# A change to a kernel

A Trainium2 kernel in raw Bass. Each change is traced through the code before it is run; then its result is given, and at the end why.

## The inputs

From the reference program:

~~~python
kernel_name = 'mk_seq_postln_d1_jaxref_r4_8f460c'
~~~

The reference program's inputs, by name, type and shape:

~~~text
L0_attn_x: float32 [1, 4096, 256]
L0_attn_Wd_q_w: float32 [256, 128]
L0_attn_Wd_q_b: float32 [128]
L0_attn_Wu_q_w: float32 [128, 256]
L0_attn_Wu_q_b: float32 [256]
L0_attn_Wq_r_w: float32 [128, 256]
L0_attn_Wq_r_b: float32 [256]
L0_attn_Wk_r_w: float32 [256, 256]
L0_attn_Wk_r_b: float32 [256]
L0_attn_Wd_kv_w: float32 [256, 128]
L0_attn_Wd_kv_b: float32 [128]
L0_attn_Wu_k_w: float32 [128, 256]
L0_attn_Wu_k_b: float32 [256]
L0_attn_Wu_v_w: float32 [128, 256]
L0_attn_Wu_v_b: float32 [256]
L0_attn_Wo_w: float32 [256, 256]
L0_attn_Wo_b: float32 [256]
L0_ffn_weight_int8: int8 [256, 256]
L0_ffn_weight_scale: float32 [256, 1]
L0_ffn_bias: float32 [256]
~~~

## The kernel

This version passes the check below. Parts that the changes do not touch are left out, as marked.

~~~python
import numpy as np
import concourse.bass as bass
from concourse import mybir
from contextlib import ExitStack
S = 4096
D = 256
DQ = 128
H = 16
HD = D // H
EPS = 1e-5
SCALE = 1.0 / float(np.sqrt(np.float32(H + DQ + DQ)))
CH = 512
NCH = S // CH
HALF = S // 2
TH = HALF // 128
NT = 2 * H
PAIRS = NT // 2
KT = S // 128
QB = HALF // CH
BATCHES1 = ((TH, 22), (22, 28), (28, KT))
BATCHES2 = ((0, 12), (12, 22), (22, KT))
UPPER = KT // 2
BY_VECTOR = (15, 30, 31)
# ... lines 24 to 30 stand in the diff
    low, high = ([kt for kt in half if kt not in by_vector(t)] for half in (range(UPPER), range(UPPER, KT)))
    both = min(len(low), len(high))
    blocks = [b for n in range(both) for j in range(QB) for b in ((low[n], j), (high[n], j))]
    return blocks + [(kt, j) for kt in low[both:] + high[both:] for j in range(QB)]
HEAD_BLOCKS = [head_blocks(t) for t in range(NT)]
GROUPS = [(t, blocks[n:n + SLOT]) for t, blocks in enumerate(HEAD_BLOCKS) for n in range(0, len(blocks), SLOT)]
STEPS_ALL = len(GROUPS)
HEAD_STEP = [next(g for g, (of, _) in enumerate(GROUPS) if of == t) for t in range(NT)] + [STEPS_ALL]
TILES = [(t, kt) for t in range(NT) for kt in by_vector(t)]
# ... lines 40 to 46 stand in the diff
BEHIND = 4
VECTOR_LATE = 4
URGENT = 4
def value_steps(t):
    length = HEAD_STEP[t + 1] - HEAD_STEP[t]
    steps = []
    for k in range(KT):
        s = HEAD_STEP[t] + LAG + k * length // KT
        s = max(s, steps[-1] + 1 if steps else 0)
        while s % SLOTS not in VALUE_PHASES:
# ... lines 57 to 64 left out
        first = TURN[t] + BEHIND if t else 0
# ... lines 66 to 77 left out
def value_bank(t):
    return BANKS[(t + 1) % 2]
# ... lines 80 to 82 left out
    at = [[] for _ in range(STEPS_ALL + 1)]
# ... lines 84 to 103 left out
    before = g - RING // SLOT
# ... lines 105 to 113 left out
HALF_CH = NCH // 2
DKV, DQ_, KR_, UK_, KHI, QR_, UQ_, QHI = range(8)
K_GROUPS, Q_GROUPS = (DKV, KR_, UK_, KHI), (DQ_, QR_, UQ_, QHI)
def make_products():
    order = [("p", c, e) for c in range(HALF_CH) for e in range(8)]
    late = range(HALF_CH, NCH)
# ... lines 120 to 126 left out
PRODUCTS = make_products()
DONE = {p: n + 1 for n, p in enumerate(PRODUCTS)}
EARLY_PRODUCTS = 8 * HALF_CH
LATE_BANKS = 5
PRODUCT_BANK = {p: n % 8 if n < EARLY_PRODUCTS else (n - EARLY_PRODUCTS) % LATE_BANKS for n, p in enumerate(PRODUCTS)}
BANK_BEFORE = {p: max((q for q in PRODUCTS[:n] if PRODUCT_BANK[q] == PRODUCT_BANK[p]), key=DONE.get, default=None)
               for n, p in enumerate(PRODUCTS)}
Q_LENGTH_BANKS, K_LENGTH_BANK, SMALL_BANK = (5, 6), 6, 7
PARTS = [(c, n) for c in range(HALF_CH) for n in "kq"] + [(c, "k") for c in range(HALF_CH, NCH)] \
    + [(c, "q") for c in range(HALF_CH, NCH)]
ROTATED = {p: 3 * (n + 1) for n, p in enumerate(PARTS)}
# ... lines 138 to 143 stand in the diff
        steps += [(name, c, n) for name in ("add", "high") for n in "kq"]
        steps += [("square", c, n) for n in "kq"] + [("low", c, n) for n in "kq"]
    for n in "kq":
        steps += [(name, c, n) for c in range(HALF_CH, NCH) for name in ("add", "high", "square", "low")]
    return steps
STEP = {p: n + 1 for n, p in enumerate(make_vector_steps())}
assert len(PROJECT_STEP) == TH and NORM_BLOCK + TH + 8 < QB * CYCLES
# ... lines 151 to 172 left out
MAGIC = 1.5 * 2.0 ** 23
# ... lines 174 to 176 left out
def build(nc, xT_d, x_d, w_d, bias_d, rows_d, tab_d, sel_d, ident_d, w8_d, out_d,
# ... lines 178 to 184 left out
    AX = mybir.AxisListType.X
    ds = bass.ds
    ctx = ExitStack()
    with ctx:
        def sb(name, shape, dt):
            return ctx.enter_context(nc.sbuf_tensor(name, shape, dt))
        def sem(name):
            return ctx.enter_context(nc.semaphore(name))
# ... lines 193 to 214 left out
        rows = sb("rows", [128, 4, D], fp32)
# ... lines 216 to 231 left out
        Vh = [sb(f"Vh{p}", [128, KT, 2 * HD], fp32) for p in range(2)]
        pool_a = sb("parts_or_sums", [128, 4 * 3 * CH], fp32)
        parts = {n: [pool_a[:, (2 * m + p) * 2 * CH:(2 * m + p + 1) * 2 * CH].bitcast(fp16)
                     .rearrange("p (a k c) -> p a k c", a=2, k=2) for p in range(2)] for m, n in enumerate("kq")}
        shift = pool_a[:, 8 * CH:9 * CH].bitcast(fp16).rearrange("p (h n) -> p h n", h=2)
        o_raw, turned, row_inv = (pool_a[:, n * CH:(n + 1) * CH] for n in range(3))
        o_norm = [pool_a[:, (3 + p) * CH:(4 + p) * CH] for p in range(2)]
        few = CH // 32
        sum_inv = sb("sum_inv", [128, few], fp32)
# ... lines 241 to 247 stand in the diff
        kmax_row = sb("kmax_row", [1, 32 + 128], fp32)
        gmax = sb("gmax", [128, H], fp32)
        grest = sb("grest", [H, 128], fp32)
        gpart = sb("gpart", [H, 3, 128], bf16)
        bn = sb("bn", [128, 32, 6], fp32)
        mv = sb("mv", [128, 32, 2], fp32)
        rstd = sb("rstd", [128, 32], fp32)
        nmr = sb("nmr", [128, 32], fp32)
        minus_half = sb("minus_half", [128, TH], fp32)
        arena = sb("arena", [128, 30 * 1024], fp32)
        def cut(at, shape, dt=fp32):
# ... lines 259 to 270 left out
        xT = [cut((10 + p) * K1, (2, CH)) for p in range(2)]
# ... lines 272 to 276 left out
        def ring(at, n=1):
# ... lines 278 to 281 left out
        bits = arena[:, 12 * K1:14 * K1]
        mantissa = arena[:, 14 * K1:16 * K1]
        power = arena[:, 16 * K1:18 * K1]
        poly = [arena[:, (18 + 2 * p) * K1:(20 + 2 * p) * K1] for p in range(2)]
        Y = cut(22 * K1, (KT, D))
        qf = arena[:, 8 * K1:16 * K1]
# ... lines 288 to 291 left out
        Q3 = cut(2 * K1, (HALF,), bf16)
        P3 = arena[:, 3 * K1:5 * K1]
        whole = cut(5 * K1, (2, CH))
        rest = cut(6 * K1, (2, CH))
        thirds = [cut(7 * K1 + n * CH, (2, CH), bf16) for n in range(3)]
# ... lines 297 to 303 stand in the diff
        s_w = sem("first_weights_in")
        s_w2 = sem("other_weights_in")
        s_c = sem("constants_in")
        s_x = [sem(f"x_chunk_in{p}") for p in range(2)]
        s_tab = [sem(f"tables_in{p}") for p in range(2)]
        s_mm = sem("projected")
# ... lines 310 to 318 left out
        s_const = sem("constants_made")
        s_row = sem("shift_row_made")
        s_rows_in = sem("shift_rows_in")
        s_scaled = sem("biases_scaled")
        s_bias = sem("biases_added")
        s_len = sem("squared_lengths")
        s_shift = sem("shifts_made")
        s_m = sem("shifts_out")
        s_vout = sem("values_out")
        s_v0 = sem("first_values")
# ... lines 329 to 331 left out
        s_range = sem("range_step")
        s_sums = sem("sums_begun")
# ... lines 334 to 347 left out
        e_fin = sem("first_tiles_normed_by_scalar")
        e_zv = sem("last_tiles_normed_by_vector")
        e_am = sem("row_abs_max")
        e_zb = sem("second_half_plus_bias")
        e_t1 = sem("abs_max_row")
# ... lines 353 to 359 stand in the diff
        e_ff = sem("ffn_product")
        e_y2 = sem("ffn_added")
# ... lines 362 to 368 left out
        class Attention:
            def __init__(self, tag):
                self.stack = [sem(f"{tag}stack_in{p}") for p in range(2)]
# ... lines 372 to 378 left out
                self.heads = [sem(f"{tag}heads_in{p}") for p in range(2)]
# ... lines 380 to 390 left out
        fast, full = Attention("a_"), Attention("f_")
        b_qk = sem("block_scores")
        b_bits = sem("block_bits")
        b_split = sem("bits_split")
        b_poly = sem("polynomial_step")
        b_exp = sem("vector_exps")
# ... lines 397 to 401 left out
        def load_stack(sp, s, t, par):
            h = t % H
            for half in range(2):
                low = 64 * half
# ... lines 406 to 413 left out
        def load_shift(sp, s, t, par):
            for half in range(2):
                sp.dma_start(Qst[par][64 * half + HK:64 * half + HK + 1, :], m_rows[ds(t, 1), :]).then_inc(s, 16)
# ... lines 417 to 420 left out
        def load_values(sp, s, t, par):
            sp.dma_start(Vh[par][:, :, 0:HD],
                         v_dram[ds(t % H, 1), :, :].rearrange("a p (t r) -> (a p) t r", r=HD)).then_inc(s, 16)
        def load_thirds(sp, s, t):
            h = t % H
            def head_rows(src, at, first, n, copies):
                part = src[first:first + n, ds(at, 1), :, :].rearrange("a h r c -> (a h) r c")
# ... lines 428 to 433 left out
        def store_head(sp, a, t, count, par):
            sp.wait_ge(a.norm, NORM0 + NSTEP * count + 5)
            for j in range(QB):
                sp.dma_start(o_rows[ds(t, 1), :, j * CH:(j + 1) * CH].rearrange("a r c -> (a r) c"),
                             o_norm[par][32 * j:32 * j + HD, :]).then_inc(a.out[par], 16)
        def attention_sync(sp, a, first, end):
            for t in range(first, end):
                par = t % 2
                sp.wait_ge(a.qk, QK0 + HEAD_STEP[t + 1])
                load_stack(sp, a.stack[par], t + 2, par)
# ... lines 444 to 452 stand in the diff
        EVERY, MOST = slice(0, 128), slice(0, 128 - 2 * HD)
        def last_heads(sp, a):
            for par in range(2):
                first = 128 - (2 - par) * HD
                sp.wait_ge(a.norm, NORM0 + NSTEP * (NT - 2 + par) + 5)
                for j in range(QB):
                    sp.dma_start(heads_out(1, 1, j * CH, CH, slice(first, first + HD)),
                                 o_norm[par][32 * j:32 * j + HD, :]).then_inc(a.last, 16)
        def attention_tensor(pe, a):
            def score_block(out, par, kt, j):
                low = 64 * (kt // UPPER)
                at = kt % UPPER * 128
                return nc.tensor.matmul(out, Kst[par][low:low + HK + 1, at:at + 128],
                                        Qst[par][low:low + HK + 1, j * CH:(j + 1) * CH], start=True, stop=True)
            def scores(g):
                t, blocks = GROUPS[g]
                if g == HEAD_STEP[t]:
                    pe.wait_ge(a.stack[t % 2], STACK_INC * (t // 2 + 1))
                for k, (kt, j) in enumerate(blocks):
                    last = score_block(bank(g % SLOTS * SLOT + k), t % 2, kt, j)
                last.then_inc(a.qk, 1)
# ... lines 474 to 479 stand in the diff
                    pe.wait_ge(p_added, c - PROJECT_CYCLE)
                if n - 1 in COPY_AFTER:
                    pe.wait_ge(a.norm, NORM0 + NSTEP * COPY_AFTER[n - 1] + 1)
                if n:
                    pe.wait_ge(b_bits, n)
                score_block(bank(block_bank(n)), t % 2, kt, j).then_inc(b_qk, 1)
            def values(t, kt):
# ... lines 487 to 492 stand in the diff
                        pe.wait_ge(s_ones, ONES_ALL)
                vector = kt in by_vector(t)
                if vector:
                    c = TILES.index((t, kt))
                    pe.wait_ge(b_exp, c + 1)
                for j in range(QB):
                    at = None if vector else PLACE[t, kt, j]
                    moving = poly[c % 2][:, j * CH:(j + 1) * CH] if vector else ring(at)
                    last = nc.tensor.matmul(bank(value_bank(t))[32 * j:32 * j + 32, :],
                                            Vh[t % 2][:, kt, :], moving, start=kt == first, stop=kt == last_kt)
                last.then_inc(a.pv, 1)
            def project_first(n):
                if n == 0:
                    pe.wait_ge(a.heads[0], 16 * 2)
                    pe.wait_ge(a.yb, KT)
                pe.wait_ge(b_bits, QB * (PROJECT_CYCLE + n + 1))
# ... lines 509 to 546 left out
        def serial_attention_tensor(pe, a):
            with pe.Fori(0, NT) as t:
                pe.wait_ge(a.stack[0], 7 * 16 * (t + 1))
# ... lines 550 to 564 left out
        def serial_attention_scalar(act, a):
            with act.Fori(0, NT) as t:
                for kt in range(KT):
                    act.wait_ge(a.qk, QK0 + KT * t + kt + 1)
                    act.wait_ge(a.pv, PV0 + KT * t + kt)
                    nc.scalar.activation(P3, bank(0, QB), ACT.Exp, scale=EXP_SCALE,
                                         bias=small[:, 8 + (kt in BY_VECTOR):9 + (kt in BY_VECTOR)]).then_inc(a.exp, 1)
# ... lines 572 to 575 left out
        def serial_attention_sync(sp, a):
            def one(t, par):
                sp.wait_ge(a.qk, QK0 + KT * t)
                load_thirds(sp, a.stack[0], t)
                sp.dma_start(Q3[KR:KM, :],
                             m3_rows[:, ds(t, 1), :].rearrange("a b c -> a (b c)")).then_inc(a.stack[0], 16)
                sp.wait_ge(a.pv, PV0 + KT * t)
                load_values(sp, a.vh[0], t, 0)
# ... lines 584 to 590 stand in the diff
                sp.wait_ge(a.out[par], 1 + 16 * QB * PAIRS)
            for k in range(2):
                sp.dma_start(heads_out(1, k, 0, HALF), o_dram[1, k * 128:(k + 1) * 128, :]).then_inc(a.heads[1], 16)
        def add_tiles(dve, a, n, b):
            y2 = Y[:, 2 * n:2 * n + 2, :]
            dve.wait_ge(a.proj, n + 1)
            nc.vector.tensor_tensor(y2, bank(b).rearrange("p (a b) -> p a b", a=2), y2, ALU.add).then_inc(a.added, 1)
# ... lines 598 to 600 left out
        def tile_stats(s, n):
            for t in (2 * n, 2 * n + 1):
                nc.vector.bn_stats(bn[:, t, :], Y[:, t, :]).then_inc(s, 1)
# ... lines 604 to 606 left out
        def stats(dve, a, tiles):
            for t in tiles:
                nc.vector.bn_stats(bn[:, t, :], Y[:, t, :]).then_inc(a.bn, 1)
# ... lines 610 to 612 left out
        def deviation(s, first, end):
            nc.scalar.activation(rstd[:, first:end], mv[:, first:end, 1], ACT.Sqrt, bias=small[:, 6:7]).then_inc(s, 1)
        def inverse(dve, s, count, first, end):
            nc.vector.reciprocal(rstd[:, first:end], rstd[:, first:end]).then_inc(s, 1)
            dve.wait_ge(s, count + 1)
            nc.vector.scalar_tensor_tensor(out=nmr[:, first:end], in0=mv[:, first:end, 0], scalar=-1.0,
                                           in1=rstd[:, first:end], op0=ALU.mult, op1=ALU.mult).then_inc(s, 1)
        def norm_by_vector(s, tiles):
            for t in tiles:
                nc.vector.tensor_scalar(Y[:, t, :], Y[:, t, :], rstd[:, t:t + 1], nmr[:, t:t + 1],
                                        ALU.mult, ALU.add).then_inc(s, 1)
        def norm_by_scalar(s, tiles):
            for t in tiles:
                nc.scalar.activation(Y[:, t, :], Y[:, t, :], ACT.Identity, bias=nmr[:, t:t + 1],
                                     scale=rstd[:, t:t + 1]).then_inc(s, 1)
        def largest(s, q):
            nc.vector.tensor_reduce(absmax[:, q:q + 1], Y[:, 8 * q:8 * q + 8, :].rearrange("p t n -> p (t n)"),
                                    AX, ALU.max, apply_absolute_value=True).then_inc(s, 1)
        def add_out_bias(s):
            for t in range(KT):
                nc.gpsimd.tensor_tensor(Y[:, t, :], Y[:, t, :], bo, ALU.add).then_inc(s, 1)
# ... lines 634 to 646 stand in the diff
                if ring_need(g) > waited:
                    waited = ring_need(g)
                    act.wait_ge(a.pv, PV0 + waited)
                act.wait_ge(a.qk, QK0 + g + 1)
                k, at = len(blocks), g * SLOT % RING
                if at == RING_A and g < RING:
                    act.wait_ge(s_m, 16 * 2 * HALF_CH)
                    act.wait_ge(a.stack[1], STACK_INC)
# ... lines 655 to 662 left out
        def norm_rest(dve, a, count, i, par):
# ... lines 664 to 672 left out
            dve.wait_ge(a.out[par], 1 + 16 * QB * i)
            dve.wait_ge(a.norm, base + 4)
            nc.vector.tensor_tensor(o_norm[par], o_raw, row_inv, ALU.mult).then_inc(a.norm, 1)
            nc.vector.scalar_tensor_tensor(out=sums_ok[:, :], in0=sums, scalar=sum_low,
                                           in1=sums_ok[:, :], op0=ALU.is_ge, op1=ALU.mult).then_inc(a.norm, 1)
            dve.wait_ge(a.norm, base + 6)
            nc.vector.scalar_tensor_tensor(out=sums_ok[:, :], in0=sums, scalar=SUM_HIGH,
                                           in1=sums_ok[:, :], op0=ALU.is_le, op1=ALU.mult).then_inc(a.norm, 1)
# ... lines 681 to 693 left out
        def poly_step(dve, a, c, j):
            t = poly[c % 2]
            if j == 0:
                dve.wait_ge(b_split, 2 * (c + 1))
                if c >= 2:
                    dve.wait_ge(a.pv, PV0 + VALUE_COUNT[TILES[c - 2]])
                nc.vector.scalar_tensor_tensor(out=t, in0=mantissa, scalar=POLY[3], in1=mantissa,
                                               op0=ALU.add, op1=ALU.mult).then_inc(b_poly, 1)
            else:
# ... lines 703 to 706 left out
                last.then_inc(b_exp if j == 3 else b_poly, 1)
        def attention_vector(dve, a, hooks):
            for c in range(CYCLES):
                for j in range(QB):
                    n = QB * c + j
                    if j == 0 and c:
                        dve.wait_ge(b_split, 2 * c)
# ... lines 714 to 725 left out
            for j in range(QB):
                poly_step(dve, a, CYCLES - 1, j)
            norm_copy(dve, a, NT - 1, value_bank(NT - 1))
            norm_rest(dve, a, NT - 1, (NT - 1) // 2, (NT - 1) % 2)
# ... lines 730 to 747 stand in the diff
            sp.dma_start(ident[:, :], ident_d).then_inc(s_c, 16)
            sp.dma_start(w8[:, :, :], w8_d).then_inc(s_c, 16)
# ... lines 750 to 755 left out
            def store_parts(c, n):
                sp.wait_ge(s_dve, STEP["low", c, n])
                half, at = divmod(c, HALF_CH)
                for part in range(2):
                    dst = k_dram[part, :, c * CH:(c + 1) * CH] if n == "k" else q_dram[part, half, :, at * CH:(at + 1) * CH]
                    sp.dma_start(chunk_of(dst), parts[n][c % 2][:, part, :, :]).then_inc(s_parts[n][c % 2], 16)
            def store_whole(c, n):
# ... lines 763 to 772 stand in the diff
                sp.wait_ge(s_shift, half + 1)
# ... lines 774 to 801 stand in the diff
            sp.wait_ge(s_ev, len(PRODUCTS))
            sp.dma_start(v_dram.rearrange("h p n -> p h n"), V.rearrange("p h t r -> p h (t r)")).then_inc(s_vout, 16)
            sp.wait_ge(s_m, 16 * 2 * HALF_CH)
            for par in range(2):
                sp.wait_ge(s_parts["q"][par], 32 * HALF_CH)
                for n in "kq":
                    sp.wait_ge(s_whole[n][par], 16 * HALF_CH)
            sp.wait_ge(s_vout, 16)
# ... lines 810 to 819 stand in the diff
            bad = sp.value_load(flag[0:1, 0:1], min_val=0, max_val=1)
            with sp.If(bad == 1):
                for half in range(2):
                    for cc in range(NCH // 2):
                        for m, n in enumerate("kq"):
                            at = NCH * half + 2 * cc + m
                            c = NCH // 2 * half + cc
# ... lines 827 to 833 left out
                            for part in range(3):
# ... lines 835 to 838 left out
                                sp.dma_start(dst.rearrange("(k p) c -> p k c", k=2), thirds[part]).then_inc(t_out, 16)
                sp.wait_ge(t_out, 1 + 48 * 2 * NCH)
# ... lines 841 to 846 left out
                sp.wait_ge(g_out, 1 + 16 * NT)
                sp.wait_ge(t_rows, 1)
                sp.wait_ge(e_fin, 12)
                sp.wait_ge(e_zv, 4)
                sp.wait_ge(fast.zb, TH)
                sp.dma_start(Y, x_d.rearrange("(t p) n -> p t n", p=128)).then_inc(full.y, 16)
                serial_attention_sync(sp, full)
                sp.wait_ge(full.heads[1], 16 * 2)
# ... lines 855 to 866 left out
        def _(pe):
# ... lines 868 to 870 left out
            def product(p):
                kind, c, e = p
                b = PRODUCT_BANK[p]
                if kind == "v":
# ... lines 875 to 879 left out
                    last.then_inc(s_mm, 1)
                    return
                load = load_of(c, "q" if e in Q_GROUPS else "k")
# ... lines 883 to 894 left out
                if BANK_BEFORE[p] is not None:
                    pe.wait_ge(s_ev, DONE[BANK_BEFORE[p]])
                if e in (DKV, DQ_):
                    pe.wait_ge(s_x[load % 2], 16 * (load // 2 + 1))
                if e in (UK_, KHI):
                    pe.wait_ge(s_w2, 16)
                    pe.wait_ge(s_ev, DONE["p", c, DKV])
                if e in (QR_, UQ_, QHI):
                    pe.wait_ge(s_sum, 1)
                    pe.wait_ge(s_ev, DONE["p", c, DQ_])
                for k, (l, r) in enumerate(zip(lhsT, rhs)):
                    last = nc.tensor.matmul(bank(b), l, r, start=k == 0, stop=k == len(lhsT) - 1)
                last.then_inc(s_mm, 1)
            def lengths(n, half, b):
                pe.wait_ge(s_dve, STEP["square", HALF_CH * half + HALF_CH - 1, n])
                for k in range(2):
                    for c in range(HALF_CH):
                        at = half * HALF + c * CH
                        last = nc.tensor.matmul(PS[32 * c:32 * c + 32, b * CH:(b + 1) * CH], sel[:, k, :],
                                                sq[n][:, k, at:at + CH], start=k == 0, stop=k == 1)
# ... lines 915 to 923 stand in the diff
                    pe.wait_ge(s_ev, in_bank(Q_LENGTH_BANKS[0]))
                    lengths("q", 0, Q_LENGTH_BANKS[0])
# ... lines 926 to 957 stand in the diff
                if t % 2 == 1:
                    last.then_inc(fast.proj, 1)
            pe.wait_ge(fast.added, TH // 2 + 1)
            pe.wait_ge(s_bad, 2)
            nc.tensor.matmul(PS[0:1, 0:1], small[:, 1:2], ones[:, 0:1], start=True, stop=True).then_inc(s_count, 1)
            pe.wait_ge(s_flag, 1)
            bad = pe.value_load(flag[0:1, 0:1], min_val=0, max_val=1)
            with pe.If(bad == 1):
                with pe.Fori(0, NT) as t:
                    pe.wait_ge(g_in, 6 * 16 * (t + 1))
                    pe.wait_ge(g_m, 1 + 4 * t)
                    for qt in range(HALF // 128):
                        pe.wait_ge(g_red, 1 + HALF // 128 * t + qt)
# ... lines 971 to 974 left out
                    pe.wait_ge(g_red, 1 + HALF // 128 * (t + 1))
                    nc.tensor.transpose(PS[0:H, 0:128], gmax[:, :], ident[:, :]).then_inc(g_tr, 1)
                pe.wait_ge(g_m, 1 + 4 * NT)
# ... lines 978 to 980 left out
                pe.wait_ge(full.yb, KT)
                pe.wait_ge(full.norm, NORM0 + NSTEP * (NT - 1) + 1)
# ... lines 983 to 989 stand in the diff
            def transposes(n):
                pe.wait_ge(e_qi, n + 1)
# ... lines 992 to 1000 left out
            def products(n):
                pe.wait_ge(e_qt, n + 1)
                for g in (2 * n, 2 * n + 1):
                    if g >= 4:
                        pe.wait_ge(e_y2, g - 3)
                    for k in range(2):
                        t = 2 * g + k
                        for m in range(6):
                            c, part = m // 3, wparts[m % 3]
# ... lines 1010 to 1019 left out
        def _(act):
            act.dma_start(w[:, 0:W_KR], w_d[:, 0:W_KR]).then_inc(s_w, 16)
# ... lines 1022 to 1027 stand in the diff
                if kind == "v":
                    act.wait_ge(s_mm, DONE[p])
                    for k in range(2):
# ... lines 1031 to 1044 left out
                if c >= 2:
                    if e in (KR_, QR_):
                        act.wait_ge(s_dve, STEP["add", c - 2, n])
                    if e in (UK_, UQ_):
                        act.wait_ge(s_dve, STEP["low", c - 2, n])
                        act.wait_ge(s_whole[n][par], 16 * (c // 2))
                    if e == DQ_:
                        act.wait_ge(s_mm, DONE["p", c - 2, QHI])
                act.wait_ge(s_mm, DONE[p])
                nc.scalar.activation(dst, bank(b), ACT.Identity, bias=at,
                                     scale=1.0 if e in (DKV, DQ_) else K_SCALE if n == "k" else Q_SCALE).then_inc(s_ev, 1)
                if e in (KR_, QR_):
                    act.wait_ge(s_ev, DONE[p])
# ... lines 1058 to 1061 left out
            def shifts(half):
                act.wait_ge(s_len, (2, 4)[half])
                act.wait_ge(s_kmax, 6)
                nc.scalar.activation(shift[:, half, :], bank(Q_LENGTH_BANKS[half]), ACT.Sqrt,
# ... lines 1066 to 1074 stand in the diff
            for n in "kq":
                for par in range(2):
                    act.wait_ge(s_whole[n][par], 16 * HALF_CH)
            nc.scalar.activation(xs[:, 0:1], small[:, 6:7], ACT.Exp)
            attention_scalar(act, fast)
            nc.scalar.activation(xs[:, 0:1], small[:, 6:7], ACT.Sqrt)
            for b, (first, end) in enumerate(BATCHES1):
                act.wait_ge(fast.mv, end)
                deviation(fast.sd, first, end)
                if b != 1:
                    n = min(b, 1)
                    act.wait_ge(fast.rs, 2 * n + 2)
                    norm_by_scalar(e_fin, range(*BATCHES1[n]))
            act.wait_ge(s_flag, 1)
            bad = act.value_load(flag[0:1, 0:1], min_val=0, max_val=1)
            with act.If(bad == 1):
                nc.scalar.activation(xs[:, 0:1], small[:, 6:7], ACT.Exp)
                serial_attention_scalar(act, full)
                act.wait_ge(full.mv, KT)
                deviation(full.sd, 0, KT)
# ... lines 1095 to 1104 stand in the diff
                if n == 8:
                    act.wait_ge(e_mv2, BATCHES2[0][1])
# ... lines 1107 to 1125 left out
        def _(pool):
# ... lines 1127 to 1135 left out
            for c, n in PARTS:
                load = load_of(c, n)
                pool.wait_ge(s_tab[load % 2], 16 * (load // 2 + 1))
                pool.wait_ge(s_swap[n][c % 2], 32 * (c // 2 + 1))
                a, b, t = A[n][c % 2][0:TURNED, :], B[n][c % 2], tab[load % 2]
                nc.gpsimd.tensor_tensor(b, b, t[:, 1, :], ALU.mult).then_inc(s_rope, 1)
                nc.gpsimd.tensor_tensor(a, a, t[:, 0, :], ALU.mult).then_inc(s_rope, 1)
                pool.wait_ge(s_rope, ROTATED[c, n] - 1)
                nc.gpsimd.tensor_tensor(a, a, b, ALU.add).then_inc(s_rope, 1)
            pool.wait_ge(s_ev, len(PRODUCTS))
            few_kt = KT - len(NOT_FIRST)
            nc.gpsimd.tensor_copy(Vh[0][:, 0:few_kt, 0:HD], V[:, 0, 0:few_kt, :]).then_inc(s_v0, 1)
            nc.gpsimd.tensor_scalar(Vh[0][:, few_kt:, 0:HD], V[:, 0, few_kt:, :], 1.0 / V_SCALE, None,
                                    ALU.mult).then_inc(s_v0, 1)
            nc.gpsimd.tensor_copy(Vh[1][:, :, 0:HD], V[:, 1, :, :]).then_inc(s_v0, 1)
# ... lines 1151 to 1156 left out
            nc.gpsimd.tensor_scalar(nmr[:, 0:TH], mv[:, 0:TH, 1], EPS, None, ALU.add).then_inc(p_rs, 1)
# ... lines 1158 to 1160 left out
            nc.gpsimd.tensor_tensor(nmr[:, 0:TH], mv[:, 0:TH, 0], rstd[:, 0:TH], ALU.mult).then_inc(p_rs, 1)
            pool.wait_ge(p_rs, 3)
            nc.gpsimd.tensor_scalar(nmr[:, 0:TH], nmr[:, 0:TH], -1.0, None, ALU.mult).then_inc(p_rs, 1)
# ... lines 1164 to 1173 left out
            pool.wait_ge(e_fin, 6)
            add_ffn_bias(e_zb, 1, 0, 6)
            pool.wait_ge(e_zv, 4)
# ... lines 1177 to 1185 stand in the diff
                dve.sem_inc(a.pv, PV0)
                dve.sem_inc(a.qk, QK0)
# ... lines 1188 to 1198 left out
            nc.vector.tensor_tensor(w[:, W_UQ + 128:W_UQ + D], w[:, W_UQ + 128:W_UQ + D], w[:, W_QR + 128:W_QR + D],
                                    ALU.add).then_inc(s_sum, 1)
            dve.wait_ge(s_w, 48)
            nc.vector.tensor_scalar(bias[:, B_KR:B_QR], bias[:, B_KR:B_QR], K_SCALE, None, ALU.mult).then_inc(s_scaled, 1)
            nc.vector.tensor_scalar(bias[:, B_QR:B_UV], bias[:, B_QR:B_UV], Q_SCALE, None, ALU.mult).then_inc(s_scaled, 1)
            dve.wait_ge(s_scaled, 2)
            for n, (b, c) in enumerate(((B_KR, B_UK), (B_QR, B_UQ))):
                nc.vector.tensor_tensor(bias1[:, n:n + 1], bias[:, b + 1:b + 2], bias[:, c + 1:c + 2],
# ... lines 1207 to 1213 stand in the diff
            dve.wait_ge(s_scaled, 3)
            for k in range(2):
                nc.vector.tensor_scalar(bv_wide[:, k, :], ones[:, :], bias[:, B_UV + k:B_UV + k + 1], None, ALU.mult)
            dve.wait_ge(s_c, 16 * 4)
            nc.vector.tensor_copy(identb[:, :], ident[:, :])
            nc.vector.tensor_copy(sel[:, :, :], sel32[:, :, :]).then_inc(s_const, 1)
            def vector_step(name, c, n):
                par = c % 2
                x, hi, lo = C[n][par], parts[n][par][:, 0, :, :], parts[n][par][:, 1, :, :]
                at = STEP[name, c, n]
                if name == "add":
                    dve.wait_ge(s_ev, DONE["p", c, KHI if n == "k" else QHI])
                    dve.wait_ge(s_rope, ROTATED[c, n])
                    nc.vector.tensor_tensor(x[:, 0, :], x[:, 0, :], A[n][par], ALU.add).then_inc(s_dve, 1)
                elif name == "high":
                    if c >= 2:
                        dve.wait_ge(s_parts[n][par], 32 * (c // 2))
                    dve.wait_ge(s_dve, STEP["add", c, n])
                    nc.vector.tensor_copy(hi, x).then_inc(s_dve, 1)
                elif name == "square":
                    dve.wait_ge(s_dve, STEP["high", c, n])
                    nc.vector.tensor_tensor(sq[n][:, :, c * CH:(c + 1) * CH], hi, hi, ALU.mult).then_inc(s_dve, 1)
# ... lines 1236 to 1238 left out
            def key_lengths(half):
                dve.wait_ge(s_len, (1, 3)[half])
                nc.vector.reduce_max(kmax[:, half:half + 1], bank(K_LENGTH_BANK), AX).then_inc(s_kmax, 1)
                if half:
                    dve.wait_ge(s_kmax, 2)
                    nc.vector.tensor_tensor(kmax[:, 2:3], kmax[:, 0:1], kmax[:, 1:2], ALU.max).then_inc(s_kmax, 1)
            def key_row():
                dve.wait_ge(s_kt, 1)
                nc.vector.reduce_max(kmax_row[:, 0:32], PS[0:1, SMALL_BANK * CH:SMALL_BANK * CH + 128]
                                     .rearrange("p (c r) -> p r c", r=32), AX).then_inc(s_kmax, 1)
                dve.wait_ge(s_kmax, 4)
                nc.vector.tensor_scalar(kmax_row[:, 32:160].rearrange("p (c r) -> p c r", r=32),
                                        kmax_row[:, 0:32].unsqueeze(1).to_broadcast([1, HALF_CH, 32]),
                                        FRACTION ** 2 / SHIFT_K ** 2, None, ALU.mult).then_inc(s_kmax, 1)
# ... lines 1253 to 1255 left out
            def query_lengths(half):
                dve.wait_ge(s_len, (2, 4)[half])
                dve.wait_ge(s_shift, half + 1)
                nc.vector.reduce_max(kmax[:, 4 + half:5 + half], bank(Q_LENGTH_BANKS[half]), AX).then_inc(s_range, 1)
            for name, c, n in STEP:
# ... lines 1261 to 1271 stand in the diff
            nc.vector.memset(sums_ok[:, :], 1.0).then_inc(s_sums, 1)
            dve.wait_ge(s_bo, 1)
            nc.vector.tensor_tensor(bo, PS[:, OT * CH:OT * CH + D], bo, ALU.add).then_inc(s_bo2, 1)
            def check_range():
                dve.wait_ge(s_range, 2)
                for n in range(3):
                    nc.vector.tensor_scalar(range_ok[:, n:n + 1], kmax[:, (2, 4, 5)[n]:(2, 4, 5)[n] + 1],
                                            SQUARE_MOST, None, ALU.is_le).then_inc(s_range, 1)
                dve.wait_ge(s_range, 5)
                nc.vector.tensor_tensor(kmax[:, 4:5], kmax[:, 4:5], kmax[:, 5:6], ALU.max).then_inc(s_range, 1)
                dve.wait_ge(s_range, 6)
                nc.vector.tensor_tensor(kmax[:, 4:5], kmax[:, 4:5], kmax[:, 3:4], ALU.mult).then_inc(s_range, 1)
                dve.wait_ge(s_range, 7)
                nc.vector.tensor_scalar(range_ok[:, 3:4], kmax[:, 4:5], SHIFT_MOST ** 2, None, ALU.is_le).then_inc(s_range, 1)
                dve.wait_ge(s_range, 8)
                for n in range(4):
                    dve.wait_ge(s_range, 8 + n)
                    nc.vector.tensor_tensor(sums_ok[:, 0:1], sums_ok[:, 0:1], range_ok[:, n:n + 1],
                                            ALU.mult).then_inc(s_range, 1)
                dve.wait_ge(s_range, 12)
            def ffn_weights():
                nc.vector.tensor_tensor(wscaled, w8[:, :, :], fs2, ALU.mult).then_inc(s_wp, 1)
# ... lines 1294 to 1299 left out
            def first_stats(n):
                if n < TH:
                    nc.vector.bn_stats(bn[:, n, :], Y[:, n, :]).then_inc(fast.bn, 1)
# ... lines 1303 to 1342 left out
            with dve.If(bad == 1):
# ... lines 1344 to 1357 left out
                with dve.Fori(0, NT) as t:
                    for qt in range(HALF // 128):
                        dve.wait_ge(g_s, HALF // 128 * t + qt + 1)
                        nc.vector.reduce_max(gmax[:, qt:qt + 1], PS[:, :], AX).then_inc(g_red, 1)
# ... lines 1362 to 1381 left out
                norm_by_vector(full.z, range(KT))
                dve.wait_ge(full.z, KT)
# ... lines 1384 to 1396 stand in the diff
            dve.wait_ge(e_sc, 1)
            nc.vector.tensor_scalar(small[0:1, 4:5], small[0:1, 3:4], 1.0 / 127.0, EPS,
                                    ALU.mult, ALU.max).then_inc(e_sc, 1)
            dve.wait_ge(e_sc, 2)
            nc.vector.reciprocal(small[0:1, 5:6], small[0:1, 4:5]).then_inc(e_sc, 1)
# ... lines 1402 to 1409 stand in the diff
                    if g % (TH // 2) == 0:
                        dve.wait_ge((fast.zb, e_zb)[g // (TH // 2)], TH)
                    first = 2 * g
                    nc.vector.scalar_tensor_tensor(out=Y[:, first:first + 2, :],
                                                   in0=bank(4 + g % 4).rearrange("p (a b) -> p a b", a=2),
                                                   scalar=xs[:, 0:1], in1=Z[first // TH][:, first % TH:first % TH + 2, :],
                                                   op0=ALU.mult, op1=ALU.add).then_inc(e_y2, 1)
# ... lines 1417 to 1471 left out
~~~

## The check

Each version is built for the chip and then run in the instruction-level simulator with its race detector on. The run must end, and the outputs must be finite and agree with the reference within bounds. A version can fail by a data race, a semaphore race, a deadlock, NaN or inf, wrong values, a read of memory that it has not written, or a refusal by the build. The simulator fills memory that was never written with NaN and refuses most reads of bytes that still belong to an earlier tile.

## Change 1, to the kernel above

~~~diff
--- before.py
+++ after.py
@@ -24,7 +24,7 @@
 FIRST_BY_VECTOR = (15,)
 SLOTS, SLOT = 3, 2
 BANKS = (6, 7)
-RING = 30
+RING = 24
 def by_vector(t):
     return BY_VECTOR if t else FIRST_BY_VECTOR
 def head_blocks(t):
@@ -40,7 +40,7 @@
 CYCLES = len(TILES)
 PLACE = {(t, kt, j): (g * SLOT + k) % RING for g, (t, blocks) in enumerate(GROUPS) for k, (kt, j) in enumerate(blocks)}
 LAG = 4
-VALUE_PHASES = (0, 1)
+VALUE_PHASES = (0, 1, 2)
 BLOCK_PHASES = (2, 1)
 FIRST_BLOCKS = 14
 BEFORE = 3
@@ -138,6 +138,8 @@
 LOADS = list(range(NCH)) + list(range(HALF_CH, NCH))
 def load_of(c, n):
     return c if n == "k" or c < HALF_CH else c + HALF_CH
+LAST_OF_X = {("p", c, KHI): c for c in range(NCH)}
+LAST_OF_X.update({("p", c, DQ_): c + HALF_CH for c in range(HALF_CH, NCH)})
 def make_vector_steps():
     steps = []
     for c in range(HALF_CH):
@@ -241,7 +243,7 @@
         sums_ok = sb("sums_ok", [128, few], fp32)
         range_ok = sb("range_ok", [128, 4], fp32)
         small = sb("small", [128, 10], fp32)
-        absmax = sb("absmax", [128, 4], fp32)
+        absmax = sb("absmax", [128, 6], fp32)
         xs = sb("xs", [128, 2], fp32)
         flag = sb("flag", [1, 1], int32)
         kmax = sb("kmax", [128, 6], fp32)
@@ -297,7 +299,7 @@
         def heads_out(half, k, at, n, rows=slice(0, 128)):
             if half == 0:
                 return ctkv[rows, k * HALF + at:k * HALF + at + n]
-            return (bits, mantissa)[k][rows, at:at + n]
+            return (pool_a[:, 5 * CH:5 * CH + HALF], bits)[k][rows, at:at + n]
         PS = ctx.enter_context(nc.psum_tensor("PS", [128, 8 * CH], fp32))
         def bank(b, n=1):
             return PS[:, b * CH:(b + n) * CH]
@@ -353,7 +355,6 @@
         e_sc = sem("x_scale_step")
         e_t2 = sem("x_scale_spread")
         e_qf = sem("rounded_step")
-        e_qp = sem("rounded_step_pool")
         e_qi = sem("integers")
         e_tr = sem("integers_transposed")
         e_qt = sem("transposed_out")
@@ -444,9 +445,9 @@
                 load_shift(sp, a.stack[par], t + 2, par)
                 store_head(sp, a, t, t, par)
                 load_values(sp, a.vh[par], t + 2, par)
-        def load_heads(sp, a, half, parts):
+        def load_heads(sp, a, half, parts, until):
             for par in range(2):
-                sp.wait_ge(a.out[par], 1 + 16 * QB * (PAIRS // 2 if half == 0 else PAIRS - 1))
+                sp.wait_ge(a.out[par], 1 + 16 * QB * until // 2)
             for k, rows in parts:
                 sp.dma_start(heads_out(half, k, 0, HALF, rows),
                              o_dram[half, k * 128 + rows.start:k * 128 + rows.stop, :]).then_inc(a.heads[half], 16)
@@ -474,6 +475,9 @@
             def block(n):
                 c, j = divmod(n, QB)
                 t, kt = TILES[c]
+                if n == 0:
+                    pe.wait_ge(s_shift, 2)
+                    pe.wait_ge(s_range, 2)
                 if j == 0 and kt == by_vector(t)[0]:
                     pe.wait_ge(a.stack[t % 2], STACK_INC * (t // 2 + 1))
                 if j == 0 and PROJECT_CYCLE < c <= PROJECT_CYCLE + TH:
@@ -487,6 +491,9 @@
                 first, last_kt = VALUE_ORDER[KT * t][1], VALUE_ORDER[KT * t + KT - 1][1]
                 if kt == first:
                     pe.wait_ge(a.vh[t % 2], 16 * (t // 2 + 1))
+                    if t == 0:
+                        pe.wait_ge(s_v0, 3)
+                        pe.wait_ge(s_sums, 1)
                     if t:
                         pe.wait_ge(b_bits, COPY_BLOCK[t - 1] + 1)
                     if t == 2:
@@ -584,7 +591,7 @@
                 store_head(sp, a, t, t, par)
             for t in range(NT // 2):
                 one(t, t % 2)
-            load_heads(sp, a, 0, ((0, EVERY), (1, EVERY)))
+            load_heads(sp, a, 0, ((0, EVERY), (1, EVERY)), H)
             for t in range(NT // 2, NT):
                 one(t, t % 2)
             for par in range(2):
@@ -634,13 +641,10 @@
         def add_ffn_bias(s, half, first=0, end=TH):
             for t in range(first, end):
                 nc.gpsimd.tensor_tensor(Z[half][:, t, :], Y[:, TH * half + t, :], fb, ALU.add).then_inc(s, 1)
-        VECTOR_ROUNDS = 7
-        def scale_and_round(engine, part, s, done):
-            q = qf[:, part * 1024:(part + 1) * 1024]
-            engine.tensor_scalar(q, Y[:, 4 * part:4 * part + 4, :].rearrange("p t n -> p (t n)"), xs[:, 1:2], -128.0,
-                                 ALU.mult, ALU.max).then_inc(s, 1)
-            engine.wait_ge(s, done + 1)
-            engine.tensor_scalar(q, q, 127.0, MAGIC, ALU.min, ALU.add).then_inc(s, 1)
+        def scale_and_round(engine, part, s):
+            engine.tensor_scalar(qf[:, part * 1024:(part + 1) * 1024],
+                                 Y[:, 4 * part:4 * part + 4, :].rearrange("p t n -> p (t n)"), xs[:, 1:2], MAGIC,
+                                 ALU.mult, ALU.add).then_inc(s, 1)
         def attention_scalar(act, a):
             waited = 0
             for g, (t, blocks) in enumerate(GROUPS):
@@ -730,18 +734,18 @@
         def add_first(dve, n):
             dve.wait_ge(p_proj, n + 1)
             nc.vector.tensor_tensor(Y[:, n, :], bank(project_bank(n))[:, 0:D], Y[:, n, :], ALU.add).then_inc(p_added, 1)
+        def load_x(eng, load):
+            eng.dma_start(xT[load % 2], xT_d[:, ds(LOADS[load] * CH, CH)].rearrange("(k p) c -> p k c", k=2)).then_inc(s_x[load % 2], 16)
         block_ = ctx.enter_context(nc.Block())
         @block_.sync
         def _(sp):
-            def load_x(c, par):
-                sp.dma_start(xT[par], xT_d[:, ds(c * CH, CH)].rearrange("(k p) c -> p k c", k=2)).then_inc(s_x[par], 16)
             def load_tables(c, par):
                 sp.dma_start(tab[par], tab_d[:, :, ds(c * CH, CH)]).then_inc(s_tab[par], 16)
-            load_x(0, 0)
+            load_x(sp, 0)
             sp.dma_start(w[:, W_KR:W_UK], w_d[:, W_KR:W_UK]).then_inc(s_w, 16)
             sp.dma_start(w[:, W_UK:], w_d[:, W_UK:]).then_inc(s_w2, 16)
             load_tables(0, 0)
-            load_x(1, 1)
+            load_x(sp, 1)
             load_tables(1, 1)
             sp.dma_start(sel32[:, :, :], sel_d).then_inc(s_c, 16)
             sp.dma_start(rows[:, :, :], rows_d).then_inc(s_c, 16)
@@ -763,10 +767,8 @@
                 half, at = divmod(c, HALF_CH)
                 dst = k32_dram[:, c * CH:(c + 1) * CH] if n == "k" else q32_dram[half, :, at * CH:(at + 1) * CH]
                 sp.dma_start(chunk_of(dst), C[n][c % 2]).then_inc(s_whole[n][c % 2], 16)
-            def next_load(load, last_product, last_part):
+            def next_tables(load, last_part):
                 if load + 2 < len(LOADS):
-                    sp.wait_ge(s_mm, DONE[last_product])
-                    load_x(LOADS[load + 2], load % 2)
                     sp.wait_ge(s_rope, ROTATED[last_part])
                     load_tables(LOADS[load + 2], load % 2)
             def store_shift(half):
@@ -774,28 +776,26 @@
                 for c in range(HALF_CH):
                     sp.dma_start(m_dram[half, :, c * CH:(c + 1) * CH], shift[32 * c:32 * c + H, half, :]).then_inc(s_m, 16)
             for c in range(HALF_CH):
-                next_load(c, ("p", c, KHI), (c, "q"))
+                next_tables(c, (c, "q"))
                 for n in "kq":
                     store_parts(c, n)
                     store_whole(c, n)
             for c in range(HALF_CH, NCH):
-                next_load(c, ("p", c, KHI), (c, "k"))
+                next_tables(c, (c, "k"))
                 store_parts(c, "k")
                 store_whole(c, "k")
-            next_load(NCH, ("p", HALF_CH, DQ_), (HALF_CH, "q"))
             for par in range(2):
                 sp.wait_ge(s_parts["k"][par], 32 * HALF_CH)
                 sp.wait_ge(s_parts["q"][par], 32 * (HALF_CH // 2))
             load_stack(sp, fast.stack[0], 0, 0)
-            next_load(NCH + 1, ("p", HALF_CH + 1, DQ_), (HALF_CH + 1, "q"))
-            for c in range(HALF_CH, NCH - 1):
+            for c in range(HALF_CH, NCH):
+                next_tables(c + HALF_CH, (c, "q"))
                 store_parts(c, "q")
                 store_whole(c, "q")
-            store_shift(0)
-            store_parts(NCH - 1, "q")
-            store_whole(NCH - 1, "q")
-            sp.wait_ge(s_m, 16 * HALF_CH)
-            load_shift(sp, fast.stack[0], 0, 0)
+                if c == HALF_CH + 1:
+                    store_shift(0)
+                    sp.wait_ge(s_m, 16 * HALF_CH)
+                    load_shift(sp, fast.stack[0], 0, 0)
             load_stack(sp, fast.stack[1], 1, 1)
             load_shift(sp, fast.stack[1], 1, 1)
             store_shift(1)
@@ -810,10 +810,12 @@
             sp.wait_ge(s_v0, 3)
             sp.dma_start(Y, x_d.rearrange("(t p) n -> p t n", p=128)).then_inc(fast.y, 16)
             attention_sync(sp, fast, 0, H)
-            load_heads(sp, fast, 0, ((0, EVERY), (1, EVERY)))
-            attention_sync(sp, fast, H, NT - 2)
-            sp.wait_ge(b_exp, CYCLES)
-            load_heads(sp, fast, 1, ((0, EVERY), (1, MOST)))
+            load_heads(sp, fast, 0, ((0, EVERY), (1, EVERY)), H)
+            attention_sync(sp, fast, H, H + H // 2)
+            load_heads(sp, fast, 1, ((0, EVERY),), H + H // 2)
+            attention_sync(sp, fast, H + H // 2, NT - 2)
+            sp.wait_ge(b_split, 2 * CYCLES)
+            load_heads(sp, fast, 1, ((1, MOST),), NT - 2)
             last_heads(sp, fast)
             sp.wait_ge(fast.last, 16 * 2 * QB)
             sp.wait_ge(s_flag, 1)
@@ -915,9 +917,9 @@
                 last.then_inc(s_len, 1)
             def in_bank(b):
                 return max(n for p, n in DONE.items() if n <= EARLY_PRODUCTS and PRODUCT_BANK[p] == b)
-            pe.wait_ge(s_const, 1)
             for p in PRODUCTS:
                 if p == ("p", HALF_CH + 2, UK_):
+                    pe.wait_ge(s_const, 1)
                     pe.wait_ge(s_ev, in_bank(K_LENGTH_BANK))
                     lengths("k", 0, K_LENGTH_BANK)
                 if p == ("p", HALF_CH + 3, UK_):
@@ -926,32 +928,33 @@
                 if p == ("p", HALF_CH + 3, DQ_):
                     pe.wait_ge(s_kmax, 1)
                     lengths("k", 1, K_LENGTH_BANK)
-                if p == ("p", HALF_CH + 3, QR_):
+                if p == ("p", HALF_CH + 2, UQ_):
                     pe.wait_ge(s_ev, in_bank(SMALL_BANK))
                     pe.wait_ge(s_kmax, 3)
                     nc.tensor.transpose(PS[0:1, SMALL_BANK * CH:SMALL_BANK * CH + 128], kmax[:, 2:3], ident[:, :]).then_inc(s_kt, 1)
-                if p == ("v", 0, 0):
+                if p == ("p", HALF_CH + 3, QR_):
                     pe.wait_ge(s_kmax, 5)
                     nc.tensor.matmul(PS[:, SMALL_BANK * CH + 128:SMALL_BANK * CH + 129], kmax_row[0:1, 32:160], ones[0:1, 0:1],
                                      start=True, stop=True).then_inc(s_kt, 1)
                 if p == ("v", 0, 13):
                     lengths("q", 1, Q_LENGTH_BANKS[1])
                 product(p)
-            pe.wait_ge(s_shift, 2)
-            pe.wait_ge(s_range, 2)
+            pe.wait_ge(s_shift, 1)
+            pe.wait_ge(s_range, 1)
             pe.wait_ge(s_ev, len(PRODUCTS))
             pe.wait_ge(s_rows_in, 64)
-            pe.wait_ge(s_v0, 3)
-            pe.wait_ge(s_sums, 1)
             attention_tensor(pe, fast)
             pe.wait_ge(fast.exp, STEPS_ALL)
-            pe.wait_ge(fast.heads[1], 16 * 2)
-            for t in range(TH, KT):
-                if t == TH + 2 * value_bank(NT - 1):
+            pe.wait_ge(fast.heads[1], 16)
+            pe.wait_ge(b_bits, QB * CYCLES)
+            late = TH + 2 * value_bank(NT - 1)
+            for t in [t for t in range(TH, KT) if t not in (late, late + 1)] + [late, late + 1]:
+                if t == late:
                     pe.wait_ge(fast.norm, NORM0 + NSTEP * (NT - 1) + 1)
                 if t % 2 == 0:
                     nc.tensor.matmul(bank(t % TH // 2), identb[0:1, :], zero_row[:, :], start=True, stop=False)
                 project_tile(t, PS[:, t % TH * D:(t % TH + 1) * D], (0,), starts=False)
+            pe.wait_ge(fast.heads[1], 16 * 2)
             pe.wait_ge(fast.last, 16 * 2 * QB)
             for t in range(TH, KT):
                 last = project_tile(t, PS[:, t % TH * D:(t % TH + 1) * D], (1,), stops=t % 2 == 1)
@@ -983,7 +986,7 @@
                 project_half(pe, full, 0)
                 project_half(pe, full, 1)
                 pe.wait_ge(full.am, 2)
-            pe.wait_ge(e_am, 3)
+            pe.wait_ge(e_am, 5)
             nc.tensor.transpose(PS[0:1, 0:128], small[:, 2:3], ident[:, :]).then_inc(e_t1, 1)
             pe.wait_ge(e_sc, 3)
             nc.tensor.matmul(PS[:, CH:CH + 2], ones[0:1, :], small[0:1, 4:6], start=True, stop=True).then_inc(e_t2, 1)
@@ -1022,6 +1025,8 @@
             act.dma_start(bias[:, :], bias_d).then_inc(s_w, 16)
             act.wait_ge(s_w, 48)
             act.wait_ge(s_bias, 2)
+            act.wait_ge(s_scaled, 4)
+            nc.scalar.activation(xs[:, 0:1], small[:, 6:7], ACT.Sqrt)
             def evacuate(p):
                 kind, c, e = p
                 b = PRODUCT_BANK[p]
@@ -1066,9 +1071,9 @@
                                      scale=kmax[:, 3:4]).then_inc(s_shift, 1)
             for p in PRODUCTS:
                 evacuate(p)
-                if p == ("v", 0, 1):
-                    nc.scalar.activation(xs[:, 0:1], small[:, 6:7], ACT.Sqrt)
-                if p == ("v", 0, 2):
+                if p in LAST_OF_X and LAST_OF_X[p] + 2 < len(LOADS):
+                    load_x(act, LAST_OF_X[p] + 2)
+                if p == ("p", HALF_CH + 3, UQ_):
                     shifts(0)
                 if p == ("v", 0, 14):
                     shifts(1)
@@ -1095,10 +1100,7 @@
                 act.wait_ge(full.am, 2)
             for n in range(9):
                 if n < 8:
-                    if n < VECTOR_ROUNDS:
-                        act.wait_ge(e_qf, 2 * n + 2)
-                    else:
-                        act.wait_ge(e_qp, 2 * (n - VECTOR_ROUNDS) + 2)
+                    act.wait_ge(e_qf, n + 1)
                     nc.scalar.activation(qi[:, 4 * n:4 * n + 4, :].rearrange("p t n -> p (t n)"),
                                          qf[:, n * 1024:(n + 1) * 1024], ACT.Identity,
                                          bias=small[:, 7:8]).then_inc(e_qi, 1)
@@ -1177,9 +1179,6 @@
             add_ffn_bias(e_zb, 1, 12, 16)
             pool.wait_ge(e_fin, 12)
             add_ffn_bias(e_zb, 1, 6, 12)
-            pool.wait_ge(e_sc, 4)
-            for n in range(8 - VECTOR_ROUNDS):
-                scale_and_round(nc.gpsimd, VECTOR_ROUNDS + n, e_qp, 2 * n)
         @block_.vector
         def _(dve):
             for a in (fast, full):
@@ -1207,7 +1206,7 @@
                                         ALU.add).then_inc(s_bias, 1)
             nc.vector.memset(ones[:, :], 1.0).then_inc(s_scaled, 1)
             nc.vector.memset(zero_row[:, :], 0.0)
-            nc.vector.memset(small[:, 6:7], EPS)
+            nc.vector.memset(small[:, 6:7], EPS).then_inc(s_scaled, 1)
             nc.vector.memset(small[:, 7:8], -MAGIC)
             nc.vector.memset(small[:, 8:9], 0.0)
             nc.vector.memset(small[:, 9:10], -float(np.log(V_SCALE)))
@@ -1261,11 +1260,11 @@
                 vector_step(name, c, n)
                 if (name, n) == ("low", "k") and c == HALF_CH + 2:
                     key_lengths(0)
+                if (name, n) == ("low", "k") and c == NCH - 1:
+                    key_lengths(1)
+                if (name, n) == ("add", "q") and c == HALF_CH:
+                    key_row()
                 if (name, n) == ("low", "q") and c == HALF_CH:
-                    key_lengths(1)
-                if (name, n) == ("low", "q") and c == HALF_CH + 1:
-                    key_row()
-                if (name, n) == ("low", "q") and c == HALF_CH + 2:
                     key_column()
             query_lengths(0)
             query_lengths(1)
@@ -1384,13 +1383,19 @@
                 for q in range(2):
                     largest(full.am, q)
                 dve.wait_ge(full.zb, TH)
+            def largest_of_four(n, first):
+                nc.vector.tensor_reduce(absmax[:, 2 + n:3 + n], Y[:, first:first + 4, :].rearrange("p t n -> p (t n)"),
+                                        AX, ALU.max, apply_absolute_value=True).then_inc(e_am, 1)
             dve.wait_ge(fast.am, 2)
+            dve.wait_ge(e_fin, 4)
+            largest_of_four(0, 16)
+            dve.wait_ge(e_zv, 4)
+            largest_of_four(1, 28)
             dve.wait_ge(e_fin, 8)
-            largest(e_am, 2)
-            dve.wait_ge(e_zv, 4)
+            largest_of_four(2, 20)
             dve.wait_ge(e_fin, 12)
-            largest(e_am, 3)
-            dve.wait_ge(e_am, 2)
+            largest_of_four(3, 24)
+            dve.wait_ge(e_am, 4)
             nc.vector.reduce_max(small[:, 2:3], absmax[:, :], AX).then_inc(e_am, 1)
             dve.wait_ge(e_t1, 1)
             nc.vector.reduce_max(small[0:1, 3:4], PS[0:1, 0:128], AX).then_inc(e_sc, 1)
@@ -1402,8 +1407,8 @@
             dve.wait_ge(e_t2, 1)
             nc.vector.tensor_copy(xs[:, :], PS[:, CH:CH + 2]).then_inc(e_sc, 1)
             dve.wait_ge(e_sc, 4)
-            for n in range(VECTOR_ROUNDS):
-                scale_and_round(nc.vector, n, e_qf, 2 * n)
+            for n in range(8):
+                scale_and_round(nc.vector, n, e_qf)
             for g in range(KT // 2 + 2):
                 if g < KT // 2:
                     dve.wait_ge(e_ff, g + 1)
~~~

### Trace

1. Hunks in order.
 - `RING` 30→24: exp ring slots, `PLACE`, `ring_need`.
 - `VALUE_PHASES` gains 2: steps of value matmuls.
 - `LAST_OF_X`: map from product to x load.
 - `absmax` 4→6 columns.
 - `heads_out(1, ...)`: k=0 in `pool_a[:, 5*CH:9*CH]`, k=1 in `bits`.
 - `e_qp` removed.
 - `load_heads` gains `until`.
 - `block(0)` takes waits on `s_shift`, `s_range` 2; `values` for t=0 takes `s_v0`, `s_sums`.
 - `scale_and_round`: one instruction, no clamps, all on the vector engine.
 - `load_x` moves from the sync queue to the scalar queue; `next_tables` keeps the tables.
 - `store_shift(0)` earlier; half-1 heads loaded in two pieces.
 - Tensor queue: `s_const` later, key transpose and column matmul earlier, projection of the last tiles split around `fast.heads[1]` 16 and 32.
 - `e_am` 5; Sqrt warm-up and `s_scaled` 4; `shifts(0)` earlier; vector key steps earlier; `largest_of_four`.

2. Ring. `at = g*SLOT % RING` takes 0, 2, ..., 22. Reuse waits on `g - 12` instead of `g - 15`. Could the guard `at == RING_A` vanish? `RING_A` is not printed. The guard waits for `s_m`, which frees `shift` in `pool_a`; `bits` begins at 12*K1, which is 24 slots of 512 words, so a 24-slot ring fits below it if the ring begins at 0. If the guard belonged to slots in `pool_a`, those slots are no longer used. `ring` itself is left out; nothing printed contradicts this.

3. Value phases. `while s % SLOTS not in VALUE_PHASES` no longer skips, and `steps[-1] + 1` still puts each `s` past the step before it. Readiness of the exps is in left-out lines. With length 58 the last value of a head is nominally at 4 + 31*58//32 = 60, past the next head's first scores. That also orders the write of `o_norm[1]` at t=1 after the stack load of t=2, which the sync queue issues after its `s_parts["q"]` waits.

4. x loads. Loads 0 and 1 come from sync. After `evacuate(("p", 0, KHI))` the scalar queue issues load 2 into `xT[0]`; that evacuation waited `s_mm` for the product, the same product the old code waited for. Middle: c=6 gives load 8. Last: DQ_ of c=5 maps to 9 and gives load 11; c=6 maps to 10, 12 < 12 is false. One load per parity is in flight, because the earlier one was awaited by the tensor queue. Closed by `act.wait_ge(s_mm, DONE[p])`.

5. Key chain. `s_kmax` 3 is now awaited at `("p", 6, UQ_)`, and it needs `s_len` 3 from `lengths("k", 1)` at `("p", 7, DQ_)`. Is the second before the first? The late order is in left-out lines. An evacuation of DQ_ of c waits for QHI of c-2, which allows a staggered order with DQ_ of 7 ahead of UQ_ of 6, but does not prove it. With that order: vector reaches `key_lengths(1)` after low k 7; then add q 4 and `key_row` give `s_kmax` 5 for QR_ of 7; `key_column` gives 6; scalar reaches `shifts(0)` after UQ_ of 7, whose wait on `s_whole["q"][1]` 48 is met by c=5, stored before `store_shift(0)`. No cycle under that order.

6. Attention start. Bank 5 was read by `shifts(0)` and `query_lengths(0)`; the tensor queue waits `s_shift` 1 and `s_range` 1. Bank 6 is read by the second pair; `block(0)` waits for 2 of each. t=0 values use `BANKS[1]` = 7. Banks 0 to 4 are covered by `s_ev`. `Vh` is read only after `s_v0` 3. Does removing the early `s_v0` let exps overwrite V? V is 8192 words per partition and the Y load waits `s_v0` 3, which suggests it shares Y's place; its cut is not printed.

7. Sqrt warm-up. `small[:, 6:7]` is the fourth `s_scaled` increment, on the vector queue after the third; `act.wait_ge(s_scaled, 4)` covers it. `s_const` is still awaited before `sel`, `ident` and `ones` are used by the printed tensor instructions. Whether the tensor queue waits `s_w` itself is left out.

8. Head counts. `1 + 16 * QB * until // 2`: until 16 gives 513, 24 gives 769, 30 gives 961, that is 8, 12 and 15 heads per parity at 64 each. Rows 0:128 of half 1 are heads 16 to 23, all stored by 24. `pool_a[:, 5*CH:9*CH]` lies past `o_norm` (3*CH to 5*CH), and `shift` was sent out long before. `bits` is loaded after `b_split` 2*CYCLES. The data are ordered.

9. Semaphore of those two loads. First DMA: `load_heads(sp, fast, 1, ((0, EVERY),), H + H // 2)` adds 16 to `heads[1]`. Second: `load_heads(sp, fast, 1, ((1, MOST),), NT - 2)` adds 16 to the same semaphore. The tensor queue now does `pe.wait_ge(fast.heads[1], 16)` and reads k=0. Can the second DMA's increments help to meet 16? Between the two issues, sync waits on `a.qk`, `a.norm`, `a.out` and `b_split`, as printed; none of these is `heads[1]`.

10. Could those waits imply the first DMA's completion? `a.out` belongs to stores, `a.norm` and `b_split` to the engines, and none of their producers waits for `heads[1]`. The only `fast.heads[1]` waits printed on the tensor queue come after `fast.exp` STEPS_ALL. Being on the same sync queue is no substitute: the Trainium skill's DMA page says completion is not FIFO per issuing engine, and that two DMAs in flight on one semaphore can meet a wait with a mixture of their increments. For example 15 from the first and 1 from the second pass the wait while part of k=0 is unlanded. The old code awaited only 32, which both together must fill.

11. Do the other split waits have the same defect? `s_m` is awaited at 64 before `store_shift(1)` is issued. `s_x` and `s_tab` have one load per parity in flight. `fast.last` is awaited in full. Only `heads[1]` at 16 is open.

12. Projection banks: `late` = 16 + 2*6 = 28, so tiles 28 and 29 in bank 6 go last, after the `norm` wait; bank 7 has `b_bits` QB*CYCLES. Starts stay at even tiles. This closes.

13. Tail. Tiles 16-19 need `e_fin` 4, 20-23 need 8, 24-27 need 12, 28-31 need `e_zv` 4; columns 2 to 5 are all written, and `e_am` counts 4 then 5. `scale_and_round` gives |x| up to about 127 plus `MAGIC`, since the scale is the largest value over 127, so the clamps are idle. `e_qf` is n+1 for eight parts on one queue.

14. Ranking. The hidden late product order could still give a deadlock, but the placement fits a staggered order. The certain fault in printed lines is the wait for 16 on `heads[1]` with two unordered DMAs on it. The race detector is expected to report a semaphore race there; the same wait would also leave k=0's data unordered, but the wait is the root and is met first.

Verdict before the run: it fails with a semaphore race (chance of passing: 17 in 100).

### Result

The version passed the check. It also gave the right result on a Trainium2 chip.

## Why change 1 passed

A near version deadlocked:

~~~text
DeadlockException: Deadlock detected!
simulate(): machine quiescent with 43 timeline(s) still parked — deadlock:
  core 0 I-13799: parked on SemWait { wait: SyncWait { sync_type: semaphore, id: 122, ant_name: Some("q_whole_out1"), wait_mode: sem_ge_imm, wait_value: Some(48), wait_reg: None }, receive_overhead_ns: 4 }
  core 0 I-152: parked on SemWait { wait: SyncWait { sync_type: semaphore, id: 132, ant_name: Some("shifts_made"), wait_mode: sem_ge_imm, wait_value: Some(1), wait_reg: None }, receive_overhead_ns: 0 }
[cut]
~~~

From that version to this one:

~~~diff
--- before.py
+++ after.py
@@ -791,9 +791,8 @@
             for c in range(HALF_CH, NCH):
                 next_tables(c + HALF_CH, (c, "q"))
-                if c == HALF_CH + 1:
-                    store_shift(0)
                 store_parts(c, "q")
                 store_whole(c, "q")
                 if c == HALF_CH + 1:
+                    store_shift(0)
                     sp.wait_ge(s_m, 16 * HALF_CH)
                     load_shift(sp, fast.stack[0], 0, 0)
~~~

The easiest place to break is the earlier shift chain. The scalar queue runs `shifts(0)` only after evacuating `("p", HALF_CH + 3, UQ_)`. For c=7 that evacuation waits `act.wait_ge(s_whole[n][par], 16 * (c // 2))`, which is 48 on `s_whole["q"][1]`: the stores of chunks 1, 3 and 5.

Here sync issues `store_whole(c, "q")` for c=5 before `store_shift(0)`, whose first wait is `sp.wait_ge(s_shift, half + 1)`. So 48 is reached, UQ_ of 7 is evacuated, and `shifts(0)` raises `shifts_made`.

The near version put `store_shift(0)` above that store. Its message shows the result: one instruction parked on `q_whole_out1` at 48, another on `shifts_made` at 1. These are likely the scalar evacuation and the sync wait; the message names no engine. The rule is from the code: an in-order queue may not wait for an event that needs a later instruction of that queue.

The split `fast.heads[1]` wait at 16 drew no race report, and the chip run was right. Sync issues the second load only after `a.out[par]` reaches 961 on each parity, which needs the stores of heads 24 to 29 that it issued after the first load. By the Trainium skill's DMA page a semaphore increment lands only after every earlier write from its DMA engine. The first load has 128 rows and each of those stores has 16, so by that page's rule each uses all 16 engines, and the first load has landed before the second is issued. The detector's own rule is not shown.

The trace in hindsight. The forecast was wrong. Step 9 observed rightly that both half-1 loads add 16 to `heads[1]`, while `pe.wait_ge(fast.heads[1], 16)` awaits one. Step 10 went wrong when it held that `a.out` says nothing about the first load because it belongs to stores: those stores follow the load on the same queue and the same 16 engines, so the two loads are never in flight together. Its example of 15 increments and 1 cannot occur, and step 11's "Only `heads[1]` at 16 is open" falls with it. Step 14's "certain fault" was therefore no fault.

Step 5 reached the place that mattered, "met by c=5, stored before `store_shift(0)`", and closed it rightly, though only in passing; the near version confirms it. Step 8's 513, 769 and 961 recount correctly.

To carry over. When a store that waits for a later result is moved earlier on a sync queue, list the stores still behind it and check that none feeds the producer of that result. A partial wait on a semaphore shared by two DMAs is a hazard by the DMA page when both can be in flight; here the awaited stores between them, over all 16 engines, keep them apart.
